# A change to a kernel

A Trainium2 kernel in Tile. Each change is traced through the code before it is run; then its result is given, and at the end why.

## The inputs

From the reference program:

~~~python
kernel_name = 'mk_xattn_ffn_d1_seqx_r4_6da7fd'
~~~

The reference program's inputs, by name, type and shape:

~~~text
x: float32 [16, 256, 512]
ctx_2048: float32 [16, 256, 512]
mask_Bx1x2048_fk1: float32 [16, 1, 512]
L0_xattn_Wq: float32 [256, 256]
L0_xattn_bq: float32 [256]
L0_xattn_Wk: float32 [256, 256]
L0_xattn_bk: float32 [256]
L0_xattn_Wv: float32 [256, 256]
L0_xattn_bv: float32 [256]
L0_ffn_lut: float32 [16]
L0_ffn_gate_idx: int32 [1376, 512]
L0_ffn_up_idx: int32 [1376, 512]
L0_ffn_down_idx: int32 [512, 1376]
~~~

## The kernel

This version passes the check below.

~~~python
from collections import defaultdict
from contextlib import ExitStack
import concourse.bass as bass
import concourse.tile as tile
from concourse import mybir
from concourse.masks import make_identity
from concourse._compat import with_exitstack
F32 = mybir.dt.float32
I32 = mybir.dt.int32
AF = mybir.ActivationFunctionType
ALU = mybir.AluOpType
AX = mybir.AxisListType
PSUM = bass.MemoryType.PSUM
DRAM = bass.MemoryType.DRAM
@with_exitstack
def kernel_body(
    ctx: ExitStack,
    tc: tile.TileContext,
    x: bass.AP,
    src: bass.AP,
    mask: bass.AP,
    wqT: bass.AP,
    bq: bass.AP,
    wkT: bass.AP,
    bk: bass.AP,
    wvT: bass.AP,
    bv: bass.AP,
    lut: bass.AP,
    gate_idxT: bass.AP,
    up_idxT: bass.AP,
    down_idxT: bass.AP,
    out: bass.AP,
):
    nc = tc.nc
    P = 128
    B, C, T = x.shape
    HEADS, D = 16, 16
    LUT = lut.shape[0]
    INTER = gate_idxT.shape[1]
    NEG = 1.0e6
    EPS = 1e-5
    QK = 0.25
    NCH = T // P
    NCC = C // P
    NK = B * NCC
    NU = 2 * NK
    NH = T // P
    NO = (INTER + P - 1) // P
    AHEAD = 7
    NSTEP = NCH * NU
    PIECE = INTER // 4
    FIRST = 3
    ctx.enter_context(tc.manual_schedule())
    cpool = ctx.enter_context(tc.tile_pool(name="const", bufs=1))
    wpool = ctx.enter_context(tc.tile_pool(name="ffnw", bufs=1))
    rpool = ctx.enter_context(tc.tile_pool(name="res", bufs=2))
    xpool = ctx.enter_context(tc.tile_pool(name="xT", bufs=3))
    dpool = ctx.enter_context(tc.tile_pool(name="dram", bufs=1, space=DRAM))
    ps_a = ctx.enter_context(tc.tile_pool(name="ps_a", bufs=2, space=PSUM))
    ps_b = ctx.enter_context(tc.tile_pool(name="ps_b", bufs=4, space=PSUM))
    ident = cpool.tile([P, P], F32, tag="ident", name="ident")
    make_identity(nc, ident)
    eps = cpool.tile([P, 1], F32, tag="eps", name="eps")
    nc.vector.memset(eps, EPS)
    lut_b = cpool.tile([P, LUT], F32, tag="lut", name="lut_b")
    lut_x = cpool.tile([P, LUT // 2], I32, tag="lutx", name="lut_x")
    wg = wpool.tile([P, NH, INTER], F32, tag="wg", name="wg")
    wu = wpool.tile([P, NH, INTER], F32, tag="wu", name="wu")
    mcomp = cpool.tile([P, B, 32], F32, tag="mcomp", name="mcomp")
    x2_d = [dpool.tile([P, T], F32, tag=f"x2_{k}", name=f"x2_{k}") for k in range(NK)]
    def row_stats(pool, mv, xt, name):
        st = pool.tile([P, 6], F32, tag="bn", name=f"bn_{name}")
        nc.vector.bn_stats(st, xt)
        nc.vector.bn_aggr(mv, st)
    def row_rstd(mv, rstd, nmr):
        nc.scalar.activation(rstd, mv[:, :, 1], AF.Sqrt, bias=eps)
        nc.vector.reciprocal(rstd, rstd)
        nc.vector.scalar_tensor_tensor(nmr, mv[:, :, 0], -1.0, rstd, ALU.mult, ALU.mult)
    lut_i = lut_b.bitcast(I32)
    def look_up(pool, dst, it, name):
        rows, n = it.shape
        v = nc.vector
        def new(tag):
            return pool.tile([P, PIECE], I32, tag=tag, name=f"{tag}_{name}")[:rows, :n]
        m, ops = [], []
        def low():
            m.append(new("b0"))
            v.tensor_scalar(m[0], it, 31, 31, ALU.logical_shift_left, ALU.arith_shift_right)
        def bit(i):
            m.append(new(f"b{i}"))
            v.tensor_scalar(m[i], it, 1 << i, None, ALU.bitwise_and)
        ops.append(low)
        for i in range(1, 4):
            ops.append(lambda i=i: bit(i))
        d = dst.bitcast(I32)
        got = {}
        def leaf(k, to):
            a, c = lut_x[:rows, k : k + 1], lut_i[:rows, 2 * k : 2 * k + 1]
            v.tensor_scalar(to, m[0], a, c, ALU.bitwise_and, ALU.bitwise_xor)
            got[k] = to
        def join(level, k, k2):
            v.copy_predicated(got[k], m[level], got[k2])
        ops.append(lambda: leaf(0, d))
        ops.append(lambda: leaf(1, new("ta")))
        ops.append(lambda: join(1, 0, 1))
        ops.append(lambda: leaf(2, new("tb")))
        ops.append(lambda: leaf(3, new("ta")))
        ops.append(lambda: join(1, 2, 3))
        ops.append(lambda: join(2, 0, 2))
        ops.append(lambda: leaf(4, new("tb")))
        ops.append(lambda: leaf(5, new("ta")))
        ops.append(lambda: join(1, 4, 5))
        ops.append(lambda: leaf(6, new("tc")))
        ops.append(lambda: leaf(7, new("ta")))
        ops.append(lambda: join(1, 6, 7))
        ops.append(lambda: join(2, 4, 6))
        ops.append(lambda: join(3, 0, 4))
        return ops
    xTs = {}
    mvs = cpool.tile([P, NK, 2], F32, tag="mvs", name="mvs")
    rstds = cpool.tile([P, NK], F32, tag="rstds", name="rstds")
    nmrs = cpool.tile([P, NK], F32, tag="nmrs", name="nmrs")
    x2s, xns = {}, {}
    x3pool = []
    def load_x2(k):
        x2s[k] = rpool.tile([P, T], F32, tag="x2", name=f"x2t_{k}", bufs=4)
        nc.sync.dma_start(x2s[k], x2_d[k])
        return x2s[k]
    def stats2(k):
        row_stats(rpool, mvs[:, k, :], x2s.pop(k), f"f{k}")
    def rstd2(lo, hi):
        at = slice(4 * lo, 4 * hi)
        row_rstd(mvs[:, at, :], rstds[:, at], nmrs[:, at])
    def norm2(k):
        xns[k] = rpool.tile([P, T], F32, tag="xn2", name=f"xn2_{k}", bufs=2)
        nc.vector.tensor_scalar(
            xns[k], x2s.pop(k), rstds[:, k : k + 1], nmrs[:, k : k + 1], ALU.mult, ALU.add
        )
    def turn2(k):
        n, t = divmod(k, 4)
        if t == 0:
            pool = xpool if n % 4 < FIRST else x3pool[0]
            xTs[n] = pool.tile([P, NH, 4 * P], F32, tag="xT", name=f"xT_{n}")
        if n < FIRST:
            pt = ps_b.tile([P, 512], F32, tag="b", name=f"pt_{k}")
        else:
            pt = ps_a.tile([P, 2, 512], F32, tag="a", name=f"pt_{k}")[:, 0, :]
        xn = xns.pop(k)
        for h in range(NH):
            nc.tensor.transpose(pt[:, h * P : (h + 1) * P], xn[:, h * P : (h + 1) * P], ident)
        nc.scalar.copy(xTs[n][:, :, t * P : (t + 1) * P], pt.rearrange("p (h r) -> p h r", r=P))
    with ExitStack() as att:
        ac = att.enter_context(tc.tile_pool(name="att_const", bufs=1))
        p1 = att.enter_context(tc.tile_pool(name="att1", bufs=1))
        p2 = att.enter_context(tc.tile_pool(name="att2", bufs=2))
        pp = att.enter_context(tc.tile_pool(name="att_p", bufs=3))
        lp = att.enter_context(tc.tile_pool(name="lookup", bufs=1))
        wq = ac.tile([P, NCC, C], F32, tag="wq", name="wq")
        wk = ac.tile([P, NCC, C], F32, tag="wk", name="wk")
        wv = ac.tile([P, NCC, C], F32, tag="wv", name="wv")
        bvb = ac.tile([P, C], F32, tag="bvb", name="bvb")
        rows = ac.tile([B * NCH + 2 * NCC, P], F32, tag="rows", name="rows")
        cols = ac.tile([P, B * NCH + 2 * NCC], F32, tag="cols", name="cols")
        bqc = cols[:, B * NCH : B * NCH + NCC]
        bkc = cols[:, B * NCH + NCC : B * NCH + 2 * NCC]
        mrows = ac.tile([P, T], F32, tag="mrows", name="mrows")
        mq16, mk16 = mrows[0:B], mrows[32 : 32 + B]
        ones = mrows[96:104]
        mv1 = ac.tile([P, NK, 2], F32, tag="mv1", name="mv1")
        rstd1 = ac.tile([P, NK], F32, tag="rstd1", name="rstd1")
        nmr1 = ac.tile([P, NK], F32, tag="nmr1", name="nmr1")
        qps = [ac.tile([P, T], F32, tag=f"qp{i}", name=f"qp{i}") for i in range(4)]
        kps = [ac.tile([P, T], F32, tag=f"kp{i}", name=f"kp{i}") for i in range(4)]
        vas = [ac.tile([P, NCH, HEADS, 32], F32, tag=f"va{i}", name=f"va{i}") for i in range(2)]
        qds = [dpool.tile([8, 32, T], F32, tag=f"qd{i}", name=f"qd{i}") for i in range(2)]
        kds = [dpool.tile([8, 32, T], F32, tag=f"kd{i}", name=f"kd{i}") for i in range(2)]
        def times(row, n):
            return row.rearrange("p (o t) -> p o t", o=1).to_broadcast([1, n, T])
        xss = {}
        def load_xs(b):
            for o in range(NCC):
                xss[b, o] = rpool.tile([P, T], F32, tag="x2", name=f"xs_{b}_{o}", bufs=4)
                nc.sync.dma_start(xss[b, o], x[b, o * P : (o + 1) * P, :])
        def stats1(b):
            for o in range(NCC):
                row_stats(p2, mv1[:, b * NCC + o, :], xss.pop((b, o)), f"a{b}_{o}")
        def rstd1_of(lo, hi):
            at = slice(lo * NCC, hi * NCC)
            row_rstd(mv1[:, at, :], rstd1[:, at], nmr1[:, at])
        inp = {}
        def load_b(b):
            xn = p2.tile([P, NCC, T], F32, tag="xn", name=f"xn_{b}")
            nc.sync.dma_start(xn, x[b].rearrange("(o p) t -> p o t", p=P))
            cx = p2.tile([P, NCC, T], F32, tag="ctx", name=f"ctx_{b}")
            nc.sync.dma_start(cx, src[b].rearrange("(o p) t -> p o t", p=P))
            mb = p2.tile([P, T], F32, tag="mb", name=f"mb_{b}")
            nc.sync.dma_start(mb, mask[b, 0].partition_broadcast(P))
            inp[b] = (cx, xn, mb)
        def norm1(b, eng):
            xn = inp[b][1]
            for o in range(NCC):
                i = b * NCC + o
                eng.tensor_scalar(
                    xn[:, o, :], xn[:, o, :], rstd1[:, i : i + 1], nmr1[:, i : i + 1],
                    ALU.mult, ALU.add,
                )
        def set_ones(i):
            t = vas[i].rearrange("p c (h e) d -> p c h e d", e=2)
            for e in range(2):
                nc.gpsimd.memset(t[:, :, :, e, 16 * (1 - e) : 16 * (2 - e)], 1.0)
        cx0 = p2.tile([P, NCC, T], F32, tag="ctx", name="ctx_0")
        xn0 = p2.tile([P, NCC, T], F32, tag="xn", name="xn_0")
        mb0 = p2.tile([P, T], F32, tag="mb", name="mb_0")
        inp[0] = (cx0, xn0, mb0)
        for o in range(NCC):
            nc.sync.dma_start(xn0[:, o, :], x[0, o * P : (o + 1) * P, :])
        nc.scalar.dma_start(wk, wkT.rearrange("(o p) n -> p o n", p=P))
        nc.scalar.dma_start(cx0, src[0].rearrange("(o p) t -> p o t", p=P))
        nc.sync.dma_start(mk16, mask[:, 0, :])
        nc.sync.dma_start(mb0, mask[0, 0].partition_broadcast(P))
        w0 = pp.tile([P, 4, NCC, P], F32, tag="pt", name="w0")
        nc.gpsimd.memset(w0, 0.0)
        nc.gpsimd.memset(ones, 1.0)
        brow = pp.tile([P, P], F32, tag="pt", name="brow")
        nc.vector.memset(brow, 0.0)
        nc.vector.memset(brow[0:64, 16:P:32], NEG / QK)
        for i in range(2):
            nc.vector.memset(brow[64:P, 16 + i : P : 32], 1.0)
        mbk = pp.tile([P, T], F32, tag="pt", name="mbk")
        nc.sync.dma_start(mbk, mask[0, 0].partition_broadcast(P))
        nc.sync.dma_start(wq, wqT.rearrange("(o p) n -> p o n", p=P))
        for i, w in enumerate((bq, bk)):
            for e in range(2):
                at = 64 * i + 32 * e
                nc.gpsimd.dma_start(
                    brow[at : at + 1].rearrange("o (j e d) -> o j e d", e=2, d=D)[:, :, 0],
                    w[0:P].rearrange("(o j e d) -> o j e d", o=1, e=2, d=D)[:, :, e],
                )
        n = B * NCH
        nc.gpsimd.dma_start(rows[0:n], mask.rearrange("b o (c p) -> (b o c) p", p=P))
        for i, w in enumerate((bq, bk)):
            at = n + NCC * i
            nc.gpsimd.dma_start(rows[at : at + NCC], w.rearrange("(o p) -> o p", p=P))
        nc.gpsimd.dma_start(mq16, mask[:, 0, :])
        nc.scalar.dma_start(wv, wvT.rearrange("(o p) n -> p o n", p=P))
        nc.scalar.dma_start(bvb, bv.partition_broadcast(P))
        nc.scalar.dma_start(lut_b, lut.partition_broadcast(P))
        zeros = rpool.tile([P, T], F32, tag="rb", name="zeros", bufs=1)
        nc.gpsimd.memset(zeros, 0.0)
        def fill_rows():
            for i in (1, 0):
                nc.gpsimd.dma_start(kds[i][:, 18:32, :], zeros[0 : 8 * 14])
                nc.gpsimd.dma_start(qds[i][:, 17:32, :], zeros[0 : 8 * 15])
                nc.gpsimd.dma_start(kds[i][:, 17, :], ones)
        def load_mcomp():
            for h in range(8):
                nc.gpsimd.dma_start(
                    mcomp[16 * h : 16 * (h + 1)],
                    mask[:, 0, :].rearrange("b (a f) -> a b f", f=32),
                )
        def pad(i, e):
            w = (wk, wq)[i]
            to = w0[:, 2 * i + e].rearrange("p o (j r) -> p o j r", r=32)[:, :, :, 0:16]
            of = w[:, :, 0:P].rearrange("p o (j e d) -> p o j e d", e=2, d=D)[:, :, :, e]
            if i == 0:
                nc.vector.tensor_copy(to, of)
            else:
                nc.vector.tensor_scalar(to, of, QK, None, ALU.mult)
        def first_tile(which, e):
            i, to, m = (0, kps[e], mbk) if which == "k" else (1, qps[e], mb0)
            ps = ps_b.tile([P, 512], F32, tag="b", name=f"p{which}_first{e}")
            for o in range(NCC):
                nc.tensor.matmul(
                    ps, w0[:, 2 * i + e, o, :], inp[0][i][:, o, :],
                    start=(o == 0), stop=(o == NCC - 1),
                )
            at = 64 * (1 - i) + 32 * e
            nc.vector.scalar_tensor_tensor(to, ps, bcol[:, at : at + 1], m, ALU.add, ALU.mult)
        def warm(n):
            for _ in range(n):
                ps = ps_b.tile([P, 512], F32, tag="b", name="warm")
                nc.tensor.transpose(ps[:, :P], ident, ident)
        warm(60)
        nc.vector.tensor_scalar(mk16, mk16, -1.0, None, ALU.add)
        nc.sync.dma_start(mbk[16:P:32, :], times(mk16[0:1], 4))
        nc.sync.dma_start(mbk[17:P:32, :], ones[0:4])
        for o in range(NCC):
            row_stats(p2, mv1[:, o, :], xn0[:, o, :], f"a0_{o}")
        pad(0, 0)
        rstd1_of(0, 1)
        norm1(0, nc.vector)
        pad(1, 0)
        pc = ps_b.tile([P, 512], F32, tag="b", name="pbrow")
        nc.tensor.transpose(pc[:, :P], brow, ident)
        bcol = pp.tile([P, P], F32, tag="pt", name="bcol")
        nc.vector.tensor_copy(bcol[:, 64:P], pc[:, 64:P])
        nc.vector.tensor_scalar(bcol[:, 0:64], pc[:, 0:64], QK, None, ALU.mult)
        first_tile("k", 0)
        first_tile("q", 0)
        pc = ps_b.tile([P, 512], F32, tag="b", name="pcols")
        n += 2 * NCC
        nc.tensor.transpose(pc[:, :n], rows[:n], ident[:n, :n])
        nc.vector.tensor_copy(cols, pc[:, :n])
        nc.vector.tensor_scalar(bqc, bqc, QK, None, ALU.mult)
        nc.vector.tensor_scalar(mq16, mq16, NEG, None, ALU.mult)
        def lut_diff():
            pairs = lut_i.rearrange("p (k two) -> p two k", two=2)
            nc.vector.tensor_tensor(lut_x, pairs[:, 0], pairs[:, 1], ALU.bitwise_xor)
        nat = {}
        def project(k, which):
            b, oc = divmod(k, NCC)
            cx, xn, mb = inp[b]
            w, src_t = (wk, cx) if which == "k" else (wq, xn)
            ps = ps_b.tile([P, 512], F32, tag="b", name=f"p{which}_{k}")
            for o in range(NCC):
                nc.tensor.matmul(
                    ps, w[:, o, oc * P : (oc + 1) * P], src_t[:, o, :],
                    start=(o == 0), stop=(o == NCC - 1),
                )
            t = p1.tile([P, T], F32, tag=f"nat{which}", name=f"nat{which}_{k}")
            if which == "k":
                nc.scalar.activation(t, ps, AF.Identity, bias=bkc[:, oc : oc + 1])
            else:
                nc.scalar.activation(t, ps, AF.Identity, bias=bqc[:, oc : oc + 1], scale=QK)
            nc.gpsimd.tensor_tensor(t, t, mb, ALU.mult)
            nat[which, k] = t
        def send(k, which):
            b = k // NCC
            d, m16 = (kds, mk16) if which == "k" else (qds, mq16)
            nc.sync.dma_start(d[k % 2][:, 16, :], times(m16[b : b + 1], 8))
            nc.sync.dma_start(d[k % 2][:, 0:16, :], nat.pop((which, k)))
        def fetch(k, e):
            i = 2 * (k % 2) + e
            for d, tiles in ((kds, kps), (qds, qps)):
                nc.sync.dma_start(tiles[i], d[k % 2].rearrange("(j e) r t -> e j r t", e=2)[e])
        def project_v(k, i):
            b, half = divmod(k, 2)
            cx = inp[b][0]
            c = 2 * half + i
            ps = ps_b.tile([P, 512], F32, tag="b", name=f"pv_{b}_{c}")
            for o in range(NCC):
                nc.tensor.matmul(
                    ps[:, :C], cx[:, o, c * P : (c + 1) * P], wv[:, o, :],
                    start=(o == 0), stop=(o == NCC - 1),
                )
            vt = p2.tile([P, C], F32, tag="vt", name=f"vt_{b}_{c}")
            nc.scalar.copy(vt, ps[:, :C])
            nc.gpsimd.tensor_tensor(vt, vt, bvb, ALU.add)
            v4 = vt.rearrange("p (h e d) -> p e h d", e=2, d=D)
            a4 = vas[b % 2][:, c].rearrange("p (h e) d -> p e h d", e=2)
            m = cols[:, b * NCH + c : b * NCH + c + 1]
            for e in range(2):
                nc.gpsimd.tensor_scalar(
                    a4[:, e, :, 16 * e : 16 * e + 16], v4[:, e], m, None, ALU.mult
                )
        nms, pts, us = {}, {}, {}
        def scores(sa, sb):
            ua, ca = divmod(sa, NCH) if sa is not None else (None, None)
            ub, cb = divmod(sb, NCH) if sb is not None else (None, None)
            if ca == 0:
                nms[ua] = p2.tile([P, 4, NCH], F32, tag="nm", name=f"nm_{ua}")
            if sb is not None:
                pts[sb] = pp.tile([P, 4, T], F32, tag="pt", name=f"pt_{ub}_{cb}")
            pairs = []
            for half in range(2):
                pa = None
                pbs = {}
                if sa is not None:
                    pa = ps_a.tile([P, 2, 512], F32, tag="a", name=f"pa_{ua}_{ca}_{half}")
                for jj in range(2):
                    if sa is not None:
                        j = 2 * half + jj
                        at = slice(32 * j, 32 * j + 32)
                        nc.tensor.matmul(
                            pa[:, jj, :], qps[ua % 4][at, ca * P : (ca + 1) * P],
                            kps[ua % 4][at, :], start=True, stop=True,
                        )
                    if sb is not None:
                        j = 2 * (1 - half) + jj
                        at = slice(32 * j, 32 * j + 32)
                        pb = ps_b.tile([P, 512], F32, tag="b", name=f"pb_{ub}_{cb}_{j}")
                        nc.tensor.matmul(
                            pb, kps[ub % 4][at, cb * P : (cb + 1) * P],
                            qps[ub % 4][at, :], start=True, stop=True,
                        )
                        pbs[j] = pb
                pairs.append((half, pa, pbs))
            for half, pa, pbs in pairs:
                if pa is not None:
                    nc.vector.tensor_reduce(
                        nms[ua][:, 2 * half : 2 * half + 2, ca], pa, AX.X, ALU.max, negate=True
                    )
                for j, pb in pbs.items():
                    nc.scalar.activation(pts[sb][:, j, :], pb, AF.Exp)
        def turn_max(u):
            ps = ps_b.tile([P, 512], F32, tag="b", name=f"pmx_{u}")
            nm = nms.pop(u).rearrange("p j c -> p (j c)")
            nc.tensor.transpose(ps[: 4 * NCH, :P], nm, ident)
            mx = p2.tile([4 * NCH, P], F32, tag="mx", name=f"mx_{u}")
            nc.vector.tensor_copy(mx, ps[: 4 * NCH, :P])
            nc.gpsimd.dma_start(qps[u % 4][17 : P : 32, :].rearrange("j (c t) -> j c t", t=P), mx)
        def apply_v(u, half):
            k, e = divmod(u, 2)
            b, oc = divmod(k, NCC)
            ps = ps_b.tile([P, 512], F32, tag="b", name=f"pv_{u}_{half}")
            for i in range(2):
                c = 2 * half + i
                pt = pts.pop(NCH * u + c)
                for j in range(4):
                    nc.tensor.matmul(
                        ps[32 * j : 32 * j + 32, :], vas[b % 2][:, c, 8 * oc + 2 * j + e, :],
                        pt[:, j, :], start=(i == 0), stop=(i == 1),
                    )
            us[u, half] = rpool.tile([P, T], F32, tag=f"us{half}", name=f"us_{u}_{half}", bufs=5 - 4 * half)
            nc.scalar.copy(us[u, half], ps)
        dens, rbs = {}, {}
        def add_halves(u):
            a, b = us[u, 0], us.pop((u, 1))
            nc.gpsimd.tensor_tensor(a, a, b, ALU.add)
        def take_sums(k, e):
            if e == 0:
                dens[k] = rpool.tile([P, 32], F32, tag="den", name=f"den_{k}")
            s = us[2 * k + e, 0][16 * (1 - e) : P : 32, :]
            nc.sync.dma_start(
                dens[k][64 * e : 64 * e + 64, :], s.rearrange("j (a f) -> j a f", f=32)
            )
        def merge(k):
            a, b = us[2 * k, 0], us.pop((2 * k + 1, 0))
            for j in range(4):
                at = slice(32 * j + 16, 32 * j + 32)
                nc.sync.dma_start(a[at, :], b[at, :])
        def invert(k):
            d = dens[k]
            nc.vector.reciprocal(d, d)
            nc.vector.tensor_tensor(d, d, mcomp[:, k // NCC, :], ALU.mult)
        def send_sums(k):
            d = dens.pop(k)
            rd = dpool.tile([8, T], F32, tag=f"rd{k % 2}", name=f"rd_{k}")
            for e in range(2):
                nc.sync.dma_start(
                    rd.rearrange("(j e) t -> e j t", e=2)[e], d[64 * e : 64 * e + 64, :]
                )
            rbs[k] = rd
        def spread_sums(k):
            rb = rpool.tile([P, T], F32, tag="rb", name=f"rb_{k}", bufs=1)
            nc.sync.dma_start(
                rb, rbs[k].rearrange("h (o t) -> h o t", o=1).to_broadcast([8, 16, T])
            )
            b, oc = divmod(k, NCC)
            xr = rpool.tile([P, T], F32, tag="xr", name=f"xr_{k}", bufs=1)
            nc.sync.dma_start(xr, x[b, oc * P : (oc + 1) * P, :])
            rbs[k] = (rb, xr)
        def finish_rows(k):
            rb, xr = rbs.pop(k)
            u = us.pop((2 * k, 0))
            nc.gpsimd.tensor_tensor(rb, u, rb, ALU.mult)
            nc.gpsimd.tensor_tensor(xr, xr, rb, ALU.add)
            nc.sync.dma_start(x2_d[k], xr)
        lumps, after = defaultdict(list), defaultdict(list)
        for u in range(NU):
            lumps[4 * u + 2].append(lambda u=u: apply_v(u, 0))
            lumps[4 * u + 4].append(lambda u=u: apply_v(u, 1))
            after[4 * u + 5].append(lambda u=u: add_halves(u))
        lumps[-7].append(lambda: project(1, "k"))
        lumps[-6].append(lambda: project(1, "q"))
        after[-7].append(lambda: (pad(0, 1), pad(1, 1)))
        lumps[-5].append(lambda: first_tile("k", 1))
        lumps[-4].append(lambda: first_tile("q", 1))
        after[-6].append(lambda: send(1, "k"))
        after[-5].append(lambda: send(1, "q"))
        after[-2].append(lambda: fetch(1, 0))
        lumps[-1].append(lambda: project(2, "k"))
        lumps[0].append(lambda: project(2, "q"))
        after[1] += [lambda: send(2, "k"), lambda: send(2, "q")]
        for k in range(1, NK):
            t = 8 * k
            if k > 2:
                lumps[t - 21].append(lambda k=k: project(k, "q"))
                lumps[t - 17].append(lambda k=k: project(k, "k"))
                after[t - 19].append(lambda k=k: send(k, "q"))
                after[t - 15].append(lambda k=k: send(k, "k"))
            if k > 1:
                after[t - 12].append(lambda k=k: fetch(k, 0))
            after[t - 8].append(lambda k=k: fetch(k, 1))
        for k in range(NK):
            t = 8 * k
            after[t + 7].append(lambda k=k: take_sums(k, 0))
            after[t + 11].append(lambda k=k: (take_sums(k, 1), merge(k)))
            after[t + 13].append(lambda k=k: invert(k))
            after[t + 14].append(lambda k=k: send_sums(k))
            after[t + 17].append(lambda k=k: spread_sums(k))
            after[t + 19].append(lambda k=k: finish_rows(k))
        for u in range(NU):
            lumps[4 * u - 3].append(lambda u=u: turn_max(u))
        lumps[-3].append(lambda: project_v(0, 0))
        lumps[-2] += [lambda: project_v(0, 1), lambda: project_v(1, 0)]
        lumps[-1].append(lambda: project_v(1, 1))
        for k in range(2, NK):
            for i in range(2):
                lumps[8 * k - 15 + 4 * i].append(lambda k=k, i=i: project_v(k, i))
        for b in range(2, B):
            after[16 * b - 31].append(lambda b=b: load_b(b))
            after[16 * b - 25].append(lambda b=b: norm1(b, nc.gpsimd))
        stats_at = {1: -2, 2: 1, 3: 2, 4: 4, 5: 5}
        for b in range(6, B):
            stats_at[b] = 3 * (b - 6) + 9
        for b in range(1, B):
            if b > 2:
                after[stats_at[b] - 3].append(lambda b=b: load_xs(b))
            after[stats_at[b]].append(lambda b=b: stats1(b))
        for lo, hi in ((1, 2), (2, 6), (6, B)):
            after[stats_at[hi - 1] + (lo > 1)].append(lambda lo=lo, hi=hi: rstd1_of(lo, hi))
        after[-8] += [fill_rows, lambda: (load_xs(1), load_b(1), load_piece(lp, 0))]
        after[-7].append(lambda: set_ones(0))
        after[-4].append(lambda: set_ones(1))
        after[-2].append(lambda: norm1(1, nc.gpsimd))
        after[-2].append(lambda: load_xs(2))
        after[2].append(load_mcomp)
        after[-1].append(lut_diff)
        pieces = [
            (w, idx, h, k)
            for k in range(4)
            for w, idx in ((wg, gate_idxT), (wu, up_idxT))
            for h in range(NH)
        ]
        EARLY = 22
        its = {}
        def load_piece(pool, i):
            w, idx, h, k = pieces[i]
            it = pool.tile([P, PIECE], I32, tag="idx", name=f"idx_{i}", bufs=2)
            nc.sync.dma_start(it, idx[h * P : (h + 1) * P, k * PIECE : (k + 1) * PIECE])
            its[i] = it
        def lookups(pool, lo, hi):
            if lo not in its:
                load_piece(pool, lo)
            for i in range(lo, hi):
                w, idx, h, k = pieces[i]
                ops = look_up(pool, w[:, h, k * PIECE : (k + 1) * PIECE], its.pop(i), f"{i}")
                if i + 1 < hi:
                    load_piece(pool, i + 1)
                for op in ops:
                    op()
                    yield
        early = lookups(lp, 0, EARLY)
        busy = {s for s in stats_at.values()} | {4 * u - 3 for u in range(NU)}
        NT = 4 * FIRST
        turns = NSTEP - 2 * NT
        for i in range(16):
            after[turns - 9 - 3 * (16 - i)].append(lambda i=i: load_x2(i))
            after[turns - 5 - 3 * (16 - i)].append(lambda i=i: stats2(i))
            busy.add(turns - 5 - 3 * (16 - i))
        for i in range(NT):
            after[turns - 3 + 2 * i].append(lambda i=i: load_x2(i))
            after[turns + 2 * i].append(lambda i=i: norm2(i))
            lumps[turns + 1 + 2 * i].append(lambda i=i: turn2(i))
        after[turns - 6].append(lambda: rstd2(0, 4))
        for i in range(2):
            after[NSTEP - 3 + 2 * i].append(lambda i=i: load_x2(NT + i))
        for s in range(min(min(after), min(lumps)), NSTEP + 2):
            sa = s + AHEAD if 0 <= s + AHEAD < NSTEP else None
            sb = s if 0 <= s < NSTEP else None
            if sa is not None or sb is not None:
                scores(sa, sb)
            for fn in lumps.pop(s, ()):
                fn()
            for fn in after.pop(s, ()):
                fn()
            if s >= 0:
                n = 0 if s in stats_at.values() else 1 if s in busy or s > turns - 54 else 2
                for _ in range(n + (3 if sa is None else 0)):
                    next(early, None)
        for _ in early:
            pass
        for s in sorted(lumps):
            for fn in lumps[s]:
                fn()
        last = []
        for s in sorted(after):
            last += after[s]
    with ExitStack() as ffn:
        wd_pool = ffn.enter_context(tc.tile_pool(name="wd", bufs=1))
        xep = ffn.enter_context(tc.tile_pool(name="xe", bufs=2))
        x3pool.append(ffn.enter_context(tc.tile_pool(name="xT3", bufs=1)))
        first = ffn.enter_context(ExitStack())
        sp = first.enter_context(tc.tile_pool(name="ffns", bufs=1))
        lp = first.enter_context(tc.tile_pool(name="lookup2", bufs=1))
        f1 = first.enter_context(tc.tile_pool(name="ffn1", bufs=4))
        wd = wd_pool.tile([P, NO, T], F32, tag="wd", name="wd")
        sw = sp.tile([P, 3, 2, INTER], F32, tag="sw", name="sw")
        nblocks = NK // 4
        hds = [dpool.tile([NO, P, 4 * P], F32, tag=f"h{n}", name=f"h_{n}") for n in range(nblocks)]
        v = nc.vector
        def rows_of(o):
            return min(P, INTER - o * P)
        def store_h(n, o, ht, rows):
            nc.sync.dma_start(hds[n][o, :rows, :], ht[:rows])
        a11, a12 = wg[:, 0:2], wg[:, 2:4]
        a21, a22 = wu[:, 0:2], wu[:, 2:4]
        def combine_w(lo, hi):
            at = slice(lo, hi)
            s1, s2, s4 = (sw[:, i, :, at] for i in range(3))
            yield v.tensor_tensor(s1, a21[:, :, at], a22[:, :, at], ALU.add)
            yield v.tensor_tensor(s2, s1, a11[:, :, at], ALU.subtract)
            yield v.tensor_tensor(a21[:, :, at], a11[:, :, at], a21[:, :, at], ALU.subtract)
            yield v.tensor_tensor(s4, a12[:, :, at], s2, ALU.subtract)
        xes = {}
        def combine_x(p):
            x1, x2 = xTs[2 * p], xTs[2 * p + 1]
            b11, b21, b12, b22 = x1[:, 0:2], x1[:, 2:4], x2[:, 0:2], x2[:, 2:4]
            xe = xes[p] = xep.tile([P, 3, 2, 4 * P], F32, tag="xe", name=f"xe_{p}")
            yield v.tensor_tensor(xe[:, 0], b22, b12, ALU.subtract)
            yield v.tensor_tensor(b12, b12, b11, ALU.subtract)
            yield v.tensor_tensor(xe[:, 1], b22, b12, ALU.subtract)
            yield v.tensor_tensor(xe[:, 2], b21, xe[:, 1], ALU.subtract)
        def lookups_d():
            half = T // 2
            for o in range(NO):
                rows = rows_of(o)
                for i in range(2):
                    at = slice(i * half, (i + 1) * half)
                    it = lp.tile([P, PIECE], I32, tag="idx", name=f"idx_d{o}_{i}", bufs=2)
                    it = it[:rows, :half]
                    nc.sync.dma_start(it, down_idxT[o * P : o * P + rows, at])
                    for op in look_up(lp, wd[:rows, o, at], it, f"d{o}_{i}"):
                        op()
                        yield
        def between():
            yield from combine_w(P, 3 * P)
            yield from combine_w(3 * P, 5 * P)
            yield from lookups(lp, EARLY, 24)
            yield from combine_w(5 * P, 8 * P)
            ready.add(5)
            yield from lookups(lp, 24, len(pieces))
            yield from combine_w(8 * P, INTER)
            ready.add(8)
            yield from combine_w(0, P)
            yield from lookups_d()
        ready = set()
        todo = between()
        def fill(n):
            for _ in range(n):
                next(todo, None)
        def gate_up(n, o):
            rows = rows_of(o)
            at = slice(o * P, o * P + rows)
            ps = ps_a.tile([P, 2, 512], F32, tag="a", name=f"pgu_{n}_{o}")
            for i, w in enumerate((wg, wu)):
                for h in range(NH):
                    nc.tensor.matmul(
                        ps[:rows, i, :], w[:, h, at], xTs[n][:, h, :],
                        start=(h == 0), stop=(h == NH - 1),
                    )
            sg = rpool.tile([P, 4 * P], F32, tag="us0", name=f"sg_{n}_{o}", bufs=5)
            nc.scalar.activation(sg[:rows], ps[:rows, 0, :], AF.Silu)
            ht = f1.tile([P, 4 * P], F32, tag="ht", name=f"ht_{n}_{o}")
            v.tensor_tensor(ht[:rows], sg[:rows], ps[:rows, 1, :], ALU.mult)
            store_h(n, o, ht, rows)
        def unit(p, o, hooks):
            rows = rows_of(o)
            at = slice(o * P, o * P + rows)
            x1, x2, xe = xTs[2 * p], xTs[2 * p + 1], xes[p]
            b11, b21, b22, t1 = x1[:, 0:2], x1[:, 2:4], x2[:, 2:4], x2[:, 0:2]
            def product(i, a, b):
                ps = ps_b.tile([P, 512], F32, tag="b", name=f"p{i}_{p}_{o}")[:rows]
                for h in range(2):
                    nc.tensor.matmul(ps, a[:, h, at], b[:, h, :], start=h == 0, stop=h == 1)
                return ps
            def add(to, ps, other):
                v.tensor_tensor(to, ps, other, ALU.add)
            p1 = rpool.tile([P, 4 * P], F32, tag="us1", name=f"p1_{p}_{o}", bufs=1)[:rows]
            nc.scalar.copy(p1, product(1, a11, b11))
            w = rpool.tile([P, 4 * P], F32, tag="us0", name=f"w_{p}_{o}", bufs=5)[:rows]
            add(w, product(6, sw[:, 1], xe[:, 1]), p1)
            hooks[0]()
            fill(2)
            sg = rpool.tile([P, 4 * P], F32, tag="rb", name=f"sg_{p}_{o}", bufs=1)[:rows]
            add(sg, product(2, a12, b21), p1)
            nc.scalar.activation(sg, sg, AF.Silu)
            fill(3)
            r = rpool.tile([P, 4 * P], F32, tag="us0", name=f"r_{p}_{o}", bufs=5)[:rows]
            add(r, product(7, a21, xe[:, 0]), w)
            hooks[1]()
            fill(2)
            p5 = product(5, sw[:, 0], t1)
            add(w, p5, w)
            hb = f1.tile([P, 4 * P], F32, tag="ht", name=f"hb_{p}_{o}")[:rows]
            add(hb, p5, r)
            fill(2)
            ha = f1.tile([P, 4 * P], F32, tag="ht", name=f"ha_{p}_{o}")[:rows]
            add(ha, product(4, a22, xe[:, 2]), r)
            nc.gpsimd.tensor_tensor(ha, ha, sg, ALU.mult)
            store_h(2 * p, o, ha, rows)
            hooks[2]()
            fill(2)
            add(w, product(3, sw[:, 2], b22), w)
            nc.scalar.activation(w, w, AF.Silu)
            nc.gpsimd.tensor_tensor(hb, hb, w, ALU.mult)
            store_h(2 * p + 1, o, hb, rows)
            fill(3)
        order = [(p, o) for o in range(1, 8) for p in range(2)]
        order += [(p, o) for p in range(2) for o in range(8, NO)]
        order += [(p, o) for p in range(2, 4) for o in range(NO)]
        hooks = defaultdict(list)
        def turn_blocks(n, at):
            k = 4 * n
            def step(i):
                if i:
                    turn2(k + i - 1)
                if i < 8:
                    norm2(k + i)
                if i + 3 < 8:
                    load_x2(k + i + 3)
                if i == 8:
                    for _ in combine_x(n // 2):
                        pass
            for i in range(3):
                hooks[at - 1, 2].append(lambda i=i: load_x2(k + i))
            for i in range(9):
                hooks[at + i // 3, i % 3].append(lambda i=i: step(i))
        turn_blocks(4, order.index((1, 8)))
        turn_blocks(6, order.index((2, 2)))
        for i in range(8):
            k = 4 * 4 + 2 * i
            hooks[i, 0].append(lambda k=k: (load_x2(k), load_x2(k + 1)))
            hooks[i + 1, 0].insert(0, lambda k=k: (stats2(k), stats2(k + 1)))
        hooks[9, 1].append(lambda: rstd2(4, nblocks))
        norm2(4 * FIRST)
        norm2(4 * FIRST + 1)
        load_x2(4 * FIRST + 2)
        load_x2(4 * FIRST + 3)
        gate_up(0, 0)
        for fn in last:
            fn()
        turn2(4 * FIRST)
        turn2(4 * FIRST + 1)
        norm2(4 * FIRST + 2)
        norm2(4 * FIRST + 3)
        gate_up(1, 0)
        turn2(4 * FIRST + 2)
        turn2(4 * FIRST + 3)
        for _ in combine_x(0):
            pass
        fill(8)
        gate_up(2, 0)
        fill(10)
        gate_up(3, 0)
        for _ in combine_x(1):
            pass
        fill(2)
        def run(fns):
            for fn in fns:
                fn()
        hs = {}
        for i, (p, o) in enumerate(order):
            if p < 2 and o in (5, 8):
                while o not in ready:
                    fill(1)
            if (p, o) == (3, 2):
                parts = [xpool.tile([P, NH, 4 * P], F32, tag="xT", name=f"h0_{j}") for j in range(2)]
                parts.append(xep.tile([P, 3, 2, 4 * P], F32, tag="xe", name="h0_2")
                             .rearrange("p a b t -> p (a b) t"))
                hs[0] = []
                for j, part in enumerate(parts):
                    for q in range(4 * j, min(4 * j + 4, NO)):
                        hs[0].append(part[:, q - 4 * j, :])
                for j, part in enumerate(parts[:2]):
                    nc.sync.dma_start(part, hds[0][4 * j : 4 * j + 4].rearrange("o p t -> p o t"))
                nc.sync.dma_start(parts[2][:, 0:2], hds[0][8:10].rearrange("o p t -> p o t"))
                rows = rows_of(NO - 1)
                nc.sync.dma_start(parts[2][:rows, 2, :], hds[0][NO - 1, :rows, :])
            unit(p, o, [lambda i=i, j=j: run(hooks.pop((i, j), ())) for j in range(3)])
        for _ in todo:
            pass
        first.close()
        hp = ffn.enter_context(tc.tile_pool(name="ffnh", bufs=2))
        def load_h(n):
            h = hp.tile([P, NO, 4 * P], F32, tag="h", name=f"h_{n}")
            rows = rows_of(NO - 1)
            nc.sync.dma_start(h[:, 0 : NO - 1, :], hds[n][0 : NO - 1].rearrange("o p t -> p o t"))
            nc.sync.dma_start(h[:rows, NO - 1, :], hds[n][NO - 1, :rows, :])
            hs[n] = [h[:, o, :] for o in range(NO)]
        def down(n):
            xrs = [load_x2(4 * n + t) for t in range(4)]
            if n + 1 < nblocks:
                load_h(n + 1)
            for t in range(4):
                po = ps_b.tile([P, 512], F32, tag="b", name=f"po_{n}_{t}")
                for o in range(NO):
                    rows = rows_of(o)
                    nc.tensor.matmul(
                        po, hs[n][o][:rows, t * P : (t + 1) * P], wd[:rows, o, :],
                        start=(o == 0), stop=(o == NO - 1),
                    )
                ob = rpool.tile([P, T], F32, tag=("rb", "xr")[t % 2], name=f"ob_{n}_{t}", bufs=1)
                v.tensor_tensor(ob, po, xrs[t], ALU.add)
                b, o = divmod(4 * n + t, NCC)
                nc.sync.dma_start(out[b, o * P : (o + 1) * P, :], ob)
            hs.pop(n)
        for n in range(nblocks):
            down(n)
_INS = [
    ("x", False),
    ("ctx_2048", False),
    ("mask_Bx1x2048_fk1", False),
    ("L0_xattn_Wq", True),
    ("L0_xattn_bq", False),
    ("L0_xattn_Wk", True),
    ("L0_xattn_bk", False),
    ("L0_xattn_Wv", True),
    ("L0_xattn_bv", False),
    ("L0_ffn_lut", False),
    ("L0_ffn_gate_idx", True),
    ("L0_ffn_up_idx", True),
    ("L0_ffn_down_idx", True),
]
_OUTS = [((16, 256, 512), "float32")]
def kernel(**inputs):
    import numpy as _np
    import concourse.bacc as _bacc
    import concourse.tile as _tile
    from concourse import mybir as _mybir
    from concourse.bass_utils import run_bass_kernel_spmd as _run
    nc = _bacc.Bacc("TRN2", target_bir_lowering=False, num_devices=1)
    arrays, args = {}, []
    for name, turned in _INS:
        a = _np.asarray(inputs[name])
        a = _np.ascontiguousarray(a.T if turned else a)
        arrays[f"in_{name}_dram"] = a
        args.append(
            nc.dram_tensor(
                f"in_{name}_dram", a.shape, _mybir.dt.from_np(a.dtype), kind="ExternalInput"
            ).ap()
        )
    for i, (shape, dtype) in enumerate(_OUTS):
        dt = _mybir.dt.from_np(_np.dtype(dtype))
        args.append(nc.dram_tensor(f"out_{i}_dram", shape, dt, kind="ExternalOutput").ap())
    with _tile.TileContext(nc) as tc:
        kernel_body(tc, *args)
    r = _run(nc, [arrays], core_ids=[0])
    return r.results[0]["out_0_dram"]
~~~

## The check

Each version is built for the chip and then run in the instruction-level simulator with its race detector on. The run must end, and the outputs must be finite and agree with the reference within bounds. A version can fail by a data race, a semaphore race, a deadlock, NaN or inf, wrong values, a read of memory that it has not written, or a refusal by the build. The simulator fills memory that was never written with NaN and refuses most reads of bytes that still belong to an earlier tile. Tile gives a tile its slot at its first write; tiles of one tag take their slots in the order in which the code first writes them, while other ready work may be reordered; a deadlock over slots is found when the kernel is built.

## Change 1, to the kernel above

~~~diff
--- before.py
+++ after.py
@@ -566,7 +566,7 @@
             for fn in after.pop(s, ()):
                 fn()
             if s >= 0:
-                n = 0 if s in stats_at.values() else 1 if s in busy or s > turns - 54 else 2
+                n = 0 if s in stats_at.values() else 1 if s in busy or s > turns - 10 else 2
                 for _ in range(n + (3 if sa is None else 0)):
                     next(early, None)
         for _ in early:
@@ -614,16 +614,21 @@
             yield v.tensor_tensor(xe[:, 2], b21, xe[:, 1], ALU.subtract)
         def lookups_d():
             half = T // 2
-            for o in range(NO):
-                rows = rows_of(o)
-                for i in range(2):
-                    at = slice(i * half, (i + 1) * half)
-                    it = lp.tile([P, PIECE], I32, tag="idx", name=f"idx_d{o}_{i}", bufs=2)
-                    it = it[:rows, :half]
-                    nc.sync.dma_start(it, down_idxT[o * P : o * P + rows, at])
-                    for op in look_up(lp, wd[:rows, o, at], it, f"d{o}_{i}"):
-                        op()
-                        yield
+            parts = [(o, slice(i * half, (i + 1) * half)) for o in range(NO) for i in range(2)]
+            ids = {}
+            def load(j):
+                if j < len(parts):
+                    o, at = parts[j]
+                    it = lp.tile([P, PIECE], I32, tag="idx", name=f"idx_d{j}", bufs=2)
+                    ids[j] = it[: rows_of(o), :half]
+                    nc.sync.dma_start(ids[j], down_idxT[o * P : o * P + rows_of(o), at])
+            load(0)
+            for j, (o, at) in enumerate(parts):
+                ops = look_up(lp, wd[: rows_of(o), o, at], ids.pop(j), f"d{j}")
+                load(j + 1)
+                for op in ops:
+                    op()
+                    yield
         def between():
             yield from combine_w(P, 3 * P)
             yield from combine_w(3 * P, 5 * P)
@@ -720,33 +725,36 @@
         turn_blocks(4, order.index((1, 8)))
         turn_blocks(6, order.index((2, 2)))
         for i in range(8):
-            k = 4 * 4 + 2 * i
-            hooks[i, 0].append(lambda k=k: (load_x2(k), load_x2(k + 1)))
-            hooks[i + 1, 0].insert(0, lambda k=k: (stats2(k), stats2(k + 1)))
-        hooks[9, 1].append(lambda: rstd2(4, nblocks))
-        norm2(4 * FIRST)
-        norm2(4 * FIRST + 1)
-        load_x2(4 * FIRST + 2)
-        load_x2(4 * FIRST + 3)
+            for n, at in ((4, 8), (6, 15)):
+                hooks[at + i, 0].append(lambda k=4 * n + i: load_x2(k))
+                hooks[at + i, 1].append(lambda k=4 * n + i: stats2(k))
+        for n, at in ((4, 16), (6, 23)):
+            hooks[at, 0].append(lambda n=n: rstd2(n, n + 2))
+        k = 4 * FIRST
+        norm2(k)
+        norm2(k + 1)
+        for fn in last[:2]:
+            fn()
+        load_x2(k + 2)
+        load_x2(k + 3)
         gate_up(0, 0)
-        for fn in last:
+        gate_up(1, 0)
+        turn2(k)
+        turn2(k + 1)
+        norm2(k + 2)
+        norm2(k + 3)
+        for fn in last[2:]:
             fn()
-        turn2(4 * FIRST)
-        turn2(4 * FIRST + 1)
-        norm2(4 * FIRST + 2)
-        norm2(4 * FIRST + 3)
-        gate_up(1, 0)
-        turn2(4 * FIRST + 2)
-        turn2(4 * FIRST + 3)
         for _ in combine_x(0):
             pass
-        fill(8)
         gate_up(2, 0)
+        turn2(k + 2)
+        turn2(k + 3)
         fill(10)
         gate_up(3, 0)
         for _ in combine_x(1):
             pass
-        fill(2)
+        fill(6)
         def run(fns):
             for fn in fns:
                 fn()
@@ -778,11 +786,43 @@
             rows = rows_of(NO - 1)
             nc.sync.dma_start(h[:, 0 : NO - 1, :], hds[n][0 : NO - 1].rearrange("o p t -> p o t"))
             nc.sync.dma_start(h[:rows, NO - 1, :], hds[n][NO - 1, :rows, :])
-            hs[n] = [h[:, o, :] for o in range(NO)]
+            return h
+        HO = (NO - 1) // 2
+        last_rows = rows_of(NO - 1)
+        lo, hi = slice(0, 2 * P), slice(2 * P, 4 * P)
+        wl, wh, wz = wd[:, 0:HO], wd[:, HO : 2 * HO], wd[:last_rows, NO - 1]
+        def part_of(t, i):
+            flat = t.rearrange("p a t -> p (a t)") if len(t.shape) == 3 else t.rearrange("p a b t -> p (a b t)")
+            n = HO * 2 * P
+            return flat[:, i * n : (i + 1) * n].rearrange("p (o t) -> p o t", t=2 * P)
+        hn = {1: load_h(1), 2: load_h(2)}
+        t2 = part_of(x3pool[0].tile([P, NH, 4 * P], F32, tag="xT", name="t2"), 0)
+        t4 = hp.tile([P, HO, 2 * P], F32, tag="t4", name="t4", bufs=1)
+        s1s = [None, part_of(xpool.tile([P, NH, 4 * P], F32, tag="xT", name="s1_1"), 0)]
+        se = [None, xep.tile([P, 3, 2, 4 * P], F32, tag="xe", name="se_1")]
+        v.tensor_tensor(t2, wh[:, :, hi], wl[:, :, hi], ALU.subtract)
+        v.tensor_tensor(t2, t2, wl[:, :, lo], ALU.add)
+        v.tensor_tensor(t4, wh[:, :, lo], t2, ALU.subtract)
+        def combine_h(n):
+            h = hn[n]
+            s1, e = s1s[n % 2], se[n % 2]
+            s2, s4 = part_of(e, 0), part_of(e, 1)
+            d = e.rearrange("p a b t -> p (a b t)")[:last_rows, 2 * HO * 2 * P : (2 * HO + 1) * 2 * P]
+            a11, a21 = h[:, 0:HO, lo], h[:, 0:HO, hi]
+            a12, a22 = h[:, HO : 2 * HO, lo], h[:, HO : 2 * HO, hi]
+            yield v.tensor_tensor(s1, a21, a22, ALU.add)
+            yield v.tensor_tensor(s2, s1, a11, ALU.subtract)
+            yield v.tensor_tensor(a21, a11, a21, ALU.subtract)
+            yield v.tensor_tensor(s4, a12, s2, ALU.subtract)
+            z = h[:last_rows, NO - 1]
+            yield v.tensor_tensor(d, z[:, lo], z[:, hi], ALU.subtract)
+        def store_rows(k, ob):
+            b, o = divmod(k, NCC)
+            nc.sync.dma_start(out[b, o * P : (o + 1) * P, :], ob)
+        def new_ob(i, name):
+            return rpool.tile([P, T], F32, tag=("rb", "xr")[i], name=name, bufs=1)
         def down(n):
             xrs = [load_x2(4 * n + t) for t in range(4)]
-            if n + 1 < nblocks:
-                load_h(n + 1)
             for t in range(4):
                 po = ps_b.tile([P, 512], F32, tag="b", name=f"po_{n}_{t}")
                 for o in range(NO):
@@ -791,13 +831,61 @@
                         po, hs[n][o][:rows, t * P : (t + 1) * P], wd[:rows, o, :],
                         start=(o == 0), stop=(o == NO - 1),
                     )
-                ob = rpool.tile([P, T], F32, tag=("rb", "xr")[t % 2], name=f"ob_{n}_{t}", bufs=1)
+                ob = new_ob(t % 2, f"ob_{n}_{t}")
                 v.tensor_tensor(ob, po, xrs[t], ALU.add)
-                b, o = divmod(4 * n + t, NCC)
-                nc.sync.dma_start(out[b, o * P : (o + 1) * P, :], ob)
-            hs.pop(n)
-        for n in range(nblocks):
-            down(n)
+                store_rows(4 * n + t, ob)
+        def down7(n, t):
+            h = hn[n]
+            s1, e = s1s[n % 2], se[n % 2]
+            z, d = h[:last_rows, NO - 1], e.rearrange("p a b t -> p (a b t)")[:last_rows, 4 * HO * P :]
+            first_t, second_t = slice(t * P, (t + 1) * P), slice((t + 2) * P, (t + 3) * P)
+            xrs = [load_x2(4 * n + t), load_x2(4 * n + t + 2)]
+            def product(i, a, b, *more):
+                ps = ps_b.tile([P, 512], F32, tag="b", name=f"q{i}_{n}_{t}")[:, 0 : 2 * P]
+                for o in range(HO):
+                    nc.tensor.matmul(
+                        ps, a[:, o, first_t], b[:, o, :],
+                        start=o == 0, stop=o == HO - 1 and not more,
+                    )
+                if more:
+                    nc.tensor.matmul(ps, more[0], more[1], start=False, stop=True)
+                return ps
+            def tile_of(tag, name, bufs):
+                return rpool.tile([P, T], F32, tag=tag, name=f"{name}_{n}_{t}", bufs=bufs)[:, 0 : 2 * P]
+            def add(to, ps, other):
+                v.tensor_tensor(to, ps, other, ALU.add)
+            obs = [new_ob(i, f"ob_{n}_{t}_{i}") for i in range(2)]
+            p1 = tile_of("us1", "q1", 1)
+            nc.scalar.copy(p1, product(1, h[:, 0:HO, lo], wl[:, :, lo]))
+            add(obs[0][:, lo], product(2, h[:, HO : 2 * HO, lo], wh[:, :, lo], z[:, first_t], wz[:, lo]), p1)
+            w, r = tile_of("us0", "qw", 5), tile_of("us0", "qr", 5)
+            add(w, product(6, part_of(e, 0), t2), p1)
+            add(r, product(7, h[:, 0:HO, hi], t3), w)
+            p5 = product(5, s1, wl[:, :, hi], z[:, second_t], wz[:, hi])
+            add(w, p5, w)
+            add(obs[1][:, hi], p5, r)
+            add(obs[1][:, lo], product(4, h[:, HO : 2 * HO, hi], t4, z[:, second_t], wz[:, lo]), r)
+            add(obs[0][:, hi], product(3, part_of(e, 1), wh[:, :, hi], d[:, first_t], wz[:, hi]), w)
+            for i in (1, 0):
+                nc.gpsimd.tensor_tensor(obs[i], obs[i], xrs[i], ALU.add)
+                store_rows(4 * n + t + 2 * i, obs[i])
+        for _ in combine_h(1):
+            pass
+        down(0)
+        s1s[0] = part_of(xpool.tile([P, NH, 4 * P], F32, tag="xT", name="s1_0"), 0)
+        t3 = part_of(xpool.tile([P, NH, 4 * P], F32, tag="xT", name="t3"), 0)
+        se[0] = xep.tile([P, 3, 2, 4 * P], F32, tag="xe", name="se_0")
+        v.tensor_tensor(t3, wh[:, :, hi], wl[:, :, hi], ALU.subtract)
+        v.tensor_tensor(wl[:, :, hi], wl[:, :, hi], wl[:, :, lo], ALU.subtract)
+        for n in range(1, nblocks):
+            down7(n, 0)
+            if n + 1 < nblocks:
+                for _ in combine_h(n + 1):
+                    pass
+            down7(n, 1)
+            hn.pop(n)
+            if n + 2 < nblocks:
+                hn[n + 2] = load_h(n + 2)
 _INS = [
     ("x", False),
     ("ctx_2048", False),
~~~

### Trace

1. The diff, hunk by hunk.
 - The `early` throttle moves from `turns - 54` to `turns - 10` (lookup pacing only).
 - `lookups_d` preloads `idx` tiles one part ahead (tag `idx`, 2 bufs).
 - Statistics of blocks 4..7 move to `hooks[8..22]`, and `rstd2` is split into (4,6) at unit 16 and (6,8) at unit 23. This touches `mvs`, `rstds`, `nmrs` and tag `x2`.
 - The prologue of the FFN reorders `gate_up`, `last`, `turn2`, `combine_x` and `fill`.
 - The down projection gets seven-product code. It adds `t2`, `t3`, `t4`, `s1s`, `se` and `hn`, and touches tags `xT`, `xe`, `h`, `us0`, `us1`, `rb`, `xr` and `b`.

2. Sizes. The output shape gives B=16, C=256, T=512, so NCC=2, NK=32, NU=64, NSTEP=256, turns=232. The (3,2) load puts `hds[0][8:10]` in `parts[2][:, 0:2]` and chunk NO-1 in index 2, while `hs[0]` maps q=10 to index 2. That makes NO=11 and HO=5.

3. Throttle and `lookups_d`. Pieces 0..21 are still drained by `for _ in early`. In `lookups_d`, part j+1 takes the slot of part j-1, whose mask reads were all traced earlier, and `ids.pop(j)` precedes `load(j + 1)`. `load` stops at 22 parts. Closed.

4. Does the prologue keep its order? Steps past 257 leave `last` = finish_rows(30), take_sums/merge(31), invert, send, spread, finish(31). `last[:2]` frees us0 tiles before the two `sg` tiles need slots. `gate_up(0,0)` and `gate_up(1,0)` come before `combine_x(0)` alters block 1. `turn2(14)` and `turn2(15)` come before `gate_up(3,0)`. xn2 holds 12 and 13, then 14 and 15 after the turns. Fills of 10 + 6 = 16 cover the first two `combine_w` ranges (8 yields) before o=1..4; o=5 and o=8 are guarded by `ready`. For `combine_w(0, P)`, 20 combine yields plus 10 pieces of 19 ops make 210, while 20 units of 14 fills plus 16 give 296 before (2,0). Closed.

5. Unit indices of the hooks. `order` has 7*2=14 entries, then 2*3=6, so (1,8) is index 17 and (2,0) is index 20. Thus `order.index((2, 2))` is 22.

6. Block pair 4,5. Loads and stats of k=16..23 run at units 8..15, `rstd2(4, 6)` at (16,0) and loads of 16..18 at (16,2). `step(0)` with `norm2(16)` runs at (17,0). The scalars exist before the read.

7. Block pair 6,7: is the same true? `stats2(24+i)` runs at (15+i, 1), so `stats2(31)` is at (22,1), and `rstd2(6, 8)` is at (23,0). But `turn_blocks(6, 22)` puts `step(i)` at (22 + i//3, i%3): `norm2(24)` at (22,0), `norm2(25)` at (22,1), `norm2(26)` at (22,2). `norm2` reads `rstds[:, k : k + 1]` and `nmrs[:, k : k + 1]`.

8. Who else writes columns 24..26? `rstd2(0, 4)` writes 0..15 and `rstd2(4, 6)` writes 16..23. The old `rstd2(4, nblocks)` at (9,1), which covered 24..31, is removed. No other line writes `rstds` or `nmrs`. Dependencies follow traced order, so the later write is made to wait for these reads and no ordering can supply the values.

9. What is read? `rstds` and `nmrs` are single tiles of the const pool, live since their first write by `rstd2(0, 4)`, so columns 24..26 belong to the proper tile and do not hold another tile's bytes. They were never written, hence NaN. `tensor_scalar(... ALU.mult, ALU.add)` turns `xn2_24` into NaN; `turn2` transposes it against the identity and carries it to `xTs[6]`, then `combine_x(3)`, `unit(3, *)`, `hds[6]` and `hds[7]`, and the outputs.

10. Slots of `x2` at unit 22: 24, 25, 26 are live; `norm2(24)` precedes load 27 and load 31, and load 31 reuses the slot of 24. Load 28 follows `norm2(25)`. No deadlock.

11. Space of the new pool: 2*11*512*4 = 45056 for `h` and 5*256*4 = 5120 for `t4`, together 50176 B. `first.close()` frees `sw` (24*INTER), nine lookup tiles (9*INTER) and `ht` (8192). NO=11 and a PIECE of INTER/4 that covers every column need INTER at least 1284, so at least 42372 + 8192 = 50564 B are freed. It fits.

12. Algebra of `down7`. t2 = B22-B12+B11, t3 = B22-B12, t4 = B21-t2, and `wl` hi becomes B12-B11 after `down(0)` and after t3. Then C11=P1+P2, C12=P1+P6+P5+P3, C22=P1+P6+P7+P5 and C21=P1+P6+P7+P4, with the sign held by t4. The tail: P5 adds z_hi*wz_hi, and `d` = z_lo-z_hi in P3 corrects C12 to z_lo*wz_hi. `d` sits at 2560:2816 of 3072 elements. Correct.

13. Slots: `s1_1` follows xT_6, `t2` follows xT_7, `se_1` follows xe_3; `s1_0`, `t3` and `se_0` follow the h0 tiles after `down(0)`. `load_h(3)` comes after the last use of h_1. Each product is 256 fp32 in its own bank, the start flag falls on o=0, and GpSimd adds only SBUF tiles, which the Trainium skill's PSUM page requires. Closed.

14. Weighing. The one fault is certain on every schedule: units at index 22 normalise rows 24..26 with scale and bias columns that are filled only at index 23. Nothing in the build's space or operand rules stands in front of it. The forecast is NaN, arising from unwritten columns of a live tile; the neighbouring label, a refused unwritten read, is the nearest alternative.

Verdict before the run: it produces NaN or inf (chance of passing: 3 in 100).

### Result

The version read memory that it had not written, or went out of bounds.

~~~text
RuntimeError: Attempt to read data for sbuf tensor rstds_122 (id: 14) accessed memory that's uninitialized
~~~

## Trying a fix

Steps 7 and 8 found this fault: the refused `rstds` is the scale tile that `norm2(24)` reads at hook (22, 0), ahead of `rstd2(6, 8)`. Delaying `turn_blocks(6, ...)` to index 24 supplies finished columns while keeping the statistics spread; index 23 would still run `step(0)` first.

~~~diff
--- before.py
+++ after.py
@@ -724,5 +724,5 @@
                 hooks[at + i // 3, i % 3].append(lambda i=i: step(i))
         turn_blocks(4, order.index((1, 8)))
-        turn_blocks(6, order.index((2, 2)))
+        turn_blocks(6, order.index((2, 4)))
         for i in range(8):
             for n, at in ((4, 8), (6, 15)):
~~~

`order.index((2, 4))` is 24, so `norm2(24)` follows `rstd2(6, 8)` at (23, 0). Loads begin at (23, 2), after `stats2(31)` at (22, 1), so the four `x2` slots suffice. `combine_x(3)` ends at (26, 2), before unit 31 reads pair 3 and before the h0 loads at 33. The main remaining risk is a fault in the down projection, which the failing run may not have reached; its algebra, slots and space recount correctly. Chance of passing: 88 in 100.

The patched version passed the check.

The run confirms that index 24 is late enough for rows 24 to 31 and that the down projection, run after it, agrees with the reference; the patched version was not run on a chip. The patch cures the order itself. It gives up two units of lead for turning blocks 6 and 7 before unit 31. Moving `rstd2(6, 8)` to (22, 2) with the turn at unit 23 would also order them; no run tested that.

## Why change 1 failed

Dependencies follow the order in which instructions are written, so a read written before its producer is not made to wait for it. Before the change, `rstd2(4, nblocks)` at `hooks[9, 1]` filled all columns from 16 up long before unit 22. A chip would be harmed too (not run): rows of k = 24..27 would be scaled and shifted by whatever bytes lie in those columns.

The trace in hindsight. The cause was right, but the predicted symptom was not: the trace forecast NaN, and the run ended in a refused read. Steps 5, 7 and 8 decided it, and they hold.

Step 14 is false where it says "The forecast is NaN, arising from unwritten columns of a live tile": it named the refused read only as "the nearest alternative", and the simulator stopped at the read. Step 9's "They were never written" is true of columns 24..26 at that moment; its "hence NaN", carried through `turn2` to "the outputs", is false for this run, since it was never reached. The trace also stops one row short: `turn_blocks` appends `step(3)` to `hooks[23, 0]` before `rstd2(6, 8)` is appended there, so `norm2(27)` would read its columns unwritten too.

The pass of the patched version bears out, at the build, that the new pool of step 11 fits and that the slots of step 13 do not deadlock, and, within the simulator, that the algebra of step 12 gives the right values.

To carry over. When one statistics call is split and moved later, compute the hook index of each part and of the first `norm2` that reads its columns, for every block group; at an equal index the entry appended first runs first. In this run the simulator refused an unwritten column of a live tile at the read, before any NaN reached an output.
